# A change to a kernel

A Trainium2 kernel in raw Bass. Each change is traced through the code before it is run; then its result is given, and at the end why.

## The kernel

This version passes the check below. Parts that the changes do not touch are left out, as marked.

~~~python
from contextlib import ExitStack
import numpy as np
import concourse.bass as bass
from concourse import mybir
ALU = mybir.AluOpType
ACT = mybir.ActivationFunctionType
AX = mybir.AxisListType
F32 = mybir.dt.float32
BF16 = mybir.dt.bfloat16
U16 = mybir.dt.uint16
I32 = mybir.dt.int32
P = 128
D = 128
NB, T = 2, 1024
N = NB * T
NT = N // P
CH = 512
NC = N // CH
TPC = CH // P
LN_EPS = 1e-5
# ... lines 21 to 40 left out
CONST_COLS, CONST_W = columns([("ident", 128), ("twist", 128), ("first8", 8), ("earlier", 128), ("ones", 128), ("block_start", NT + 8)])
class Steps:
    def __init__(self, eng, sem):
        self.eng, self.sem, self.n = eng, sem, 0
    def did(self, ins):
        ins.then_inc(self.sem, 1)
        self.n += 1
        return self.n
    def after(self, n):
        self.eng.wait_ge(self.sem, n)
    def chain(self, ins):
        self.after(self.did(ins))
class Core:
    def __init__(self, nc, ctx):
        self.nc, self.ctx = nc, ctx
        self.stage_sems = []
        self.x = self.sb(ctx, "x", [P, NT, D])
        self.xn = self.sb(ctx, "xn", [P, NT, D])
        self.xnT = self.sb(ctx, "xnT", [P, N])
        self.stats = self.sb(ctx, "stats", [P, NT, 6])
        self.meanvar = self.sb(ctx, "meanvar", [P, NT, 2])
        self.rstd = self.sb(ctx, "rstd", [P, NT])
        self.zero = self.sb(ctx, "zero", [P, D])
        self.mhalf = self.sb(ctx, "mhalf", [P, NT])
        self.const = self.sb(ctx, "const", [P, CONST_W])
        self.psum = ctx.enter_context(nc.psum_tensor("psum", [P, 8, CH], F32))
    def sb(self, ctx, name, shape, dt=F32):
        return ctx.enter_context(self.nc.sbuf_tensor(name, shape, dt))
    def weight_sem(self, ctx, name):
        s = ctx.enter_context(self.nc.semaphore(name))
        self.first_stage_sem = s.num + 1
        return s
    def sem(self, ctx, name):
        s = self.nc.alloc_semaphore(name, num=self.first_stage_sem + len(self.stage_sems))
        self.stage_sems.append(s)
        return s
    def block(self, ctx):
        sems, self.stage_sems = self.stage_sems, []
        def close():
            self.nc.all_engine_barrier(sems_to_clear=range(sems[0].num, sems[-1].num + 1))
            for s in sems:
                self.nc.release_semaphore(s)
        ctx.callback(close)
        return ctx.enter_context(self.nc.Block())
    def c(self, name):
        a, w = CONST_COLS[name]
# ... lines 87 to 94 stand in the diff
        self.stat_step = core.sem(ctx, tag + "stat_step")
        self.xn_ready = core.sem(ctx, tag + "xn_ready")
        self.turned = core.sem(ctx, tag + "turned")
        self.xnT_ready = core.sem(ctx, tag + "xnT_ready")
    def vector(self, v):
# ... lines 100 to 105 stand in the diff
                v.wait_ge(self.stat_step, t + 1)
                ins = v.bn_aggr(k.meanvar[:, t, :], k.stats[:, t, :])
                ins.then_inc(self.var_ready, 1)
        def normalise(c):
            v.wait_ge(self.var_ready, TPC * (c + 1))
            v.wait_ge(self.rstd_ready, c + 1)
            for t in range(TPC * c, TPC * (c + 1)):
                v.tensor_scalar(k.xn[:, t, :], k.x[:, t, :], k.meanvar[:, t, 0:1], k.rstd[:, t:t + 1],
# ... lines 114 to 119 left out
    def pool(self, g):
        k = self.k
        for c in range(NC):
# ... lines 123 to 126 left out
            g.tensor_tensor(k.rstd[:, a:b], k.rstd[:, a:b], k.mhalf[:, a:b], ALU.pow).then_inc(self.rstd_ready, 1)
    def tensor(self, pe, c):
        k = self.k
        if c >= 2:
            pe.wait_ge(self.xnT_ready, c - 1)
        for t in range(TPC):
            pe.wait_ge(self.xn_ready, TPC * c + t + 1)
            ins = pe.transpose(k.psum[:, self.BANKS[c % 2], t * P:(t + 1) * P], k.xn[:, TPC * c + t, :], k.c("ident"))
        ins.then_inc(self.turned, 1)
    def scalar(self, act, c):
# ... lines 137 to 187 stand in the diff
        ctx_pe = core.sem(ctx, tag + "ctx_pe")
# ... lines 189 to 232 stand in the diff
                v.wait_ge(back, c + 1)
                xs = core.x[:, TPC * c:TPC * (c + 1), :].rearrange("p t d -> p (t d)")
# ... lines 235 to 251 stand in the diff
                            pe.wait_ge(ctx_act, layer - 1)
                            pe.wait_ge(hid_ready, (layer - 2) * NC + 1)
                        pe.matmul(core.psum[0:ctx_cols, 4 * ((layer + 1) % 2), 0:NB], w(ctx_name, ctx_rows), ctx_in[:, :], start=True, stop=True).then_inc(ctx_pe, 1)
                        pe.wait_ge(ctx_act, layer)
                    for c in range(NC):
# ... lines 257 to 279 stand in the diff
                    ins = act.activation(g1[:, :], core.psum[0:64, 0, 0:NB], ACT.Gelu, bias=w("gc_b1", 64), scale=SUMS)
                elif layer == 1:
                    ins = act.activation(g2[:, :], core.psum[0:32, 4, 0:NB], ACT.Gelu, bias=w("gc_b2", 32))
                else:
# ... lines 284 to 313 stand in the diff
    def w(name, rows=P):
        a, n = L0_COLS[name]
        return w0[0:rows, a:a + n]
    with ExitStack() as ctx:
        ln = LayerNorm(core, ctx, tag)
        decay = core.sb(ctx, tag + "decay", [P, 1])
        decays = core.sb(ctx, tag + "decays", [P, CH])
# ... lines 321 to 329 left out
        block = core.block(ctx)
        @block.gpsimd
        def _(g):
            ln.pool(g)
        @block.scalar
        def _(act):
            act.activation(decay[:, :], w("log_A"), ACT.Sigmoid).then_inc(decay_ready, 1)
            for c in range(NC):
                ln.scalar(act, c)
                act.wait_ge(bx_pe, c + 1)
                act.activation(bx[:, c, :], core.psum[:, c, :], ACT.Identity, bias=w("B_b")).then_inc(bx_ready, 1)
        @block.tensor
        def _(pe):
# ... lines 343 to 348 left out
            for c in range(NC):
                ln.tensor(pe, c)
                pe.wait_ge(ln.xnT_ready, c + 1)
# ... lines 352 to 357 left out
        def _(v):
# ... lines 359 to 363 left out
            for c in range(NC):
# ... lines 365 to 367 left out
                first = h[:, c * CH - 1:c * CH] if c % CPB else 0.0
                v.tensor_tensor_scan(h[:, c * CH:(c + 1) * CH], decays[:, :], bx[:, c, :], first, ALU.mult, ALU.add).then_inc(h_ready, 1)
# ... lines 370 to 375 left out
def top1_stage(core, w1, w1_in, dram_experts, sorted_x, sorted_y, cleared, scattered, gathered, call, tag):
    nc = core.nc
    E, HT = 8, 4
# ... lines 379 to 381 left out
    HALF = NC // 2
# ... lines 383 to 387 left out
    with ExitStack() as ctx:
        ln = LayerNorm(core, ctx, tag)
        logit = core.sb(ctx, tag + "logit", [P, NT, E])
        prob = core.sb(ctx, tag + "prob", [P, NT, E])
        first = core.sb(ctx, tag + "first", [P, NT, E])
# ... lines 393 to 408 left out
        rows = [core.sb(ctx, f"{tag}rows{odd}", [P, D]) for odd in range(2)]
# ... lines 410 to 438 left out
        block = core.block(ctx)
        def reach(eng, sem, count):
            if not isinstance(count, int) or count > 0:
                eng.wait_ge(sem, count)
# ... lines 443 to 451 left out
        def _(sp):
# ... lines 453 to 457 left out
            def load(pair, odd):
                reach(sp, turn_pe, pair * 2 + odd - 1)
                src = blocks_x[:, bass.ds(pair * 2 + odd, 1), :].rearrange("p o d -> p (o d)")
                sp.dma_start(rows[odd][:, :], src).then_inc(rows_in[odd], 16)
# ... lines 462 to 475 left out
        def _(g):
            ln.pool(g)
            g.wait_ge(cleared, 16)
            g.wait_ge(place_ready, 2)
            g.wait_ge(ln.xn_ready, NT)
            for t in range(NT):
                to = bass.IndirectOffsetOnAxis(ap=place_in[:, t:t + 1], axis=0)
                g.indirect_dma_start(sorted_x, to, core.xn[:, t, :], None).then_inc(scattered, 16)
            g.wait_ge(spilled, 16 * (BLOCKS // 2))
            for t in range(NT):
                at = bass.IndirectOffsetOnAxis(ap=place_out[:, t:t + 1], axis=0)
                g.indirect_dma_start(routed[:, t, :], None, sorted_y, at).then_inc(gathered[t], 16)
        @block.scalar
        def _(act):
# ... lines 490 to 493 left out
            def gate(n, odd):
# ... lines 495 to 511 left out
        def _(pe):
            pe.wait_ge(w1_in, 16)
            def logits(c):
                pe.wait_ge(ln.xnT_ready, c + 1)
# ... lines 516 to 539 left out
            def turn(pair, odd):
                pe.wait_ge(rows_in[odd], pair * 16 + 16)
                reach(pe, rowsT_ready, pair * 2 + odd)
                pe.transpose(core.psum[:, TURN, 0:P], rows[odd][:, :], core.c("ident")).then_inc(turn_pe, 1)
# ... lines 544 to 591 left out
        def _(v):
# ... lines 593 to 604 left out
            v.tensor_tensor(chosen[:, :, :].rearrange("p e t -> p t e"), first[:, :, :], wide(most[:, :]), ALU.is_equal).then_inc(chosen_ready, 1)
# ... lines 606 to 673 left out
            v.wait_ge(out_read, DOWN1 + HALF)
            for t in range(HALF * HT - 1, NT):
                add_routed(t)
def mlp_stage(core, w2, w2_in, tag):
    nc = core.nc
    HT = 4
    def w(name, j=0):
        a, n = L2_COLS[name]
        return w2[:, a + j * P:a + (j + 1) * P] if n > HT else w2[:, a + j:a + j + 1]
    with ExitStack() as ctx:
        ln = LayerNorm(core, ctx, tag)
        gate = core.sb(ctx, tag + "gate", [P, 2, CH])
# ... lines 686 to 698 left out
        block = core.block(ctx)
# ... lines 700 to 702 left out
        def _(g):
            ln.pool(g)
        @block.scalar
        def _(act):
            act.wait_ge(w2_in, 16)
            for c in range(NC):
                ln.scalar(act, c)
                for j in range(HT):
# ... lines 711 to 714 left out
                    act.activation(gate[:, n % 2, :], core.psum[:, GATE[n % 2], :], ACT.Silu, scale=w("s1", j)).then_inc(silu_ready, 1)
            act.sem_inc(gelu_ready, 1)
            with act.Fori(0, NC) as c:
                for layer, dst, scale in ((0, h1, "sh1"), (1, h2, "sh2")):
                    for j in range(HT):
                        n = layer * HT + j
                        act.wait_ge(hid_pe, c * GELUS + n + 1)
                        act.activation(dst[:, j, :], core.psum[:, HID[n % 2], :], ACT.Gelu, scale=w(scale, j)).then_inc(gelu_ready, 1)
        @block.tensor
        def _(pe):
            pe.wait_ge(w2_in, 16)
            ln.tensor(pe, 0)
            for c in range(NC):
                if c + 1 < NC:
                    ln.tensor(pe, c + 1)
                pe.wait_ge(ln.xnT_ready, c + 1)
# ... lines 731 to 758 left out
        def _(v):
# ... lines 760 to 768 left out
            v.sem_inc(added, 1)
# ... lines 770 to 778 left out
class Norm:
    BANKS = (6, 7)
    def __init__(self, core, ctx, tag, src, dst, rms=False, eps=LN_EPS):
        self.k, self.src, self.dst, self.rms, self.eps = core, src, dst, rms, eps
        self.square = core.sb(ctx, tag + "square", [P, NT])
        self.stat_step = core.sem(ctx, tag + "stat_step")
        self.var_ready = core.sem(ctx, tag + "var_ready")
        self.pool_step = core.sem(ctx, tag + "pool_step")
        self.rstd_ready = core.sem(ctx, tag + "rstd_ready")
        self.xn_ready = core.sem(ctx, tag + "xn_ready")
        self.turned = core.sem(ctx, tag + "turned")
        self.xnT_ready = core.sem(ctx, tag + "xnT_ready")
# ... lines 791 to 814 left out
    def pool(self, g):
        k = self.k
        s = Steps(g, self.pool_step)
        for c in range(NC):
# ... lines 819 to 826 left out
            g.tensor_tensor(r, r, k.mhalf[:, a:b], ALU.pow).then_inc(self.rstd_ready, 1)
    def tensor(self, pe, c):
        k = self.k
        if c >= 2:
            pe.wait_ge(self.xnT_ready, c - 1)
        for t in range(TPC):
            pe.wait_ge(self.xn_ready, TPC * c + t + 1)
            ins = pe.transpose(k.psum[:, self.BANKS[c % 2], t * P:(t + 1) * P], self.dst[:, TPC * c + t, :], k.c("ident"))
        ins.then_inc(self.turned, 1)
    def scalar(self, act, c, gain=1.0, bias=0.0):
        k = self.k
        act.wait_ge(self.turned, c + 1)
        act.activation(k.xnT[:, c * CH:(c + 1) * CH], k.psum[:, self.BANKS[c % 2], :], ACT.Identity, bias=bias, scale=gain).then_inc(self.xnT_ready, 1)
def norm_stage(core, tag):
    with ExitStack() as ctx:
        ln = Norm(core, ctx, tag, core.x, core.xn)
        block = core.block(ctx)
        @block.gpsimd
        def _(g):
            ln.pool(g)
        @block.vector
        def _(v):
            ln.vector(v)
class Split:
    PARTS = 3
    def __init__(self, core, ctx, tag, rows, scratch):
        self.k, self.rows, self.scratch = core, rows, scratch
        self.parts = [core.sb(ctx, f"{tag}parts{i}", [r, self.PARTS, 2, CH], BF16) for i, r in enumerate(rows)]
        self.rest = [core.sb(ctx, f"{tag}rest{i}", [r, CH]) for i, r in enumerate(rows)]
        self.heads_pe = core.sem(ctx, tag + "heads_pe")
        self.part_ready = core.sem(ctx, tag + "part_ready")
        self.rest_ready = core.sem(ctx, tag + "rest_ready")
        self.spilled = [[core.sem(ctx, f"{tag}spilled{i}{odd}") for odd in range(2)] for i in range(2)]
# ... lines 860 to 863 left out
    def scalar(self, act, c, sources):
        for p in range(self.PARTS):
            for i, source in enumerate(sources):
                if p == 0:
                    act.wait_ge(self.heads_pe, 2 * c + i + 1)
                    if c >= 2:
                        act.wait_ge(self.spilled[i][c % 2], 16 * (c // 2))
                else:
                    act.wait_ge(self.rest_ready, self.left(c, p, i))
                    source = self.rest[i][:, :]
                act.activation(self.parts[i][:, p, c % 2, :], source, ACT.Copy).then_inc(self.part_ready, 1)
    def vector(self, v, c, sources):
        for p in range(1, self.PARTS):
            for i, source in enumerate(sources):
                v.wait_ge(self.part_ready, self.parted(c, p - 1, i))
                if p > 1:
                    v.wait_ge(self.rest_ready, self.left(c, p - 1, i))
                elif c:
                    v.wait_ge(self.rest_ready, self.left(c - 1, self.PARTS - 1, i))
                v.tensor_tensor(self.rest[i][:, :], source if p == 1 else self.rest[i][:, :], self.parts[i][:, p - 1, c % 2, :],
                                ALU.subtract).then_inc(self.rest_ready, 1)
# ... lines 885 to 896 left out
HEADS, HD = 16, 8
GROUP = 4
def rope_project_stage(core, w3, w3_in, v_all, scratch, tag):
    nc = core.nc
    QK = 2 * 2 * D
    def w(name, rows=P):
        a, n = L1_COLS[name]
        return w3[0:rows, a:a + n]
    with ExitStack() as ctx:
        ln = LayerNorm(core, ctx, tag)
# ... lines 907 to 916 left out
        block = core.block(ctx)
# ... lines 918 to 921 left out
        def _(g):
            ln.pool(g)
        @block.sync
        def _(sp):
            for c in range(NC):
                for i in range(2):
                    sp_.sync(sp, c, i)
            sp_.landed(sp)
        @block.tensor
        def _(pe):
# ... lines 932 to 934 left out
            def turn(t):
# ... lines 936 to 938 left out
                elif t == TPC:
                    pe.wait_ge(ln.xnT_ready, NC)
# ... lines 941 to 947 left out
            for t in range(NT):
                pe.wait_ge(ln.xnT_ready, t // TPC + 1)
# ... lines 950 to 959 left out
        def _(act):
            act.wait_ge(w3_in, 16)
            for c in range(NC):
                ln.scalar(act, c)
            for c in range(NC):
                sp_.scalar(act, c, [turned_bank(c, i) for i in range(2)])
# ... lines 966 to 1014 left out
def attend_causal_stage(core, masks, masks_in, v_all, scratch, kv_heads, ones, w_out, w_out_in, b_out, out, tag):
    nc = core.nc
    guard = ones is not None
    PARTS = Split.PARTS
# ... lines 1019 to 1026 left out
    SLOTS = 2 if guard else 3
    O_BANK = (6, 7)
    MAX_BANK = (4, 5)
# ... lines 1030 to 1056 left out
    with ExitStack() as ctx:
# ... lines 1058 to 1091 left out
        block = core.block(ctx)
# ... lines 1093 to 1101 left out
        def copy_o(eng, n, half):
            eng.wait_ge(pv_pe, n * BLOCKS + LAST_OF_HALF[half] + 1)
            if n:
                eng.wait_ge(o_turned, 2 * (n - 1) + half + 1)
# ... lines 1106 to 1112 left out
        def _(sp):
            def load(n):
# ... lines 1115 to 1117 left out
                for i in range(PARTS):
                    q = scratch[0][i].rearrange("b r t -> (b r) t")[n * (G * HD):(n + 1) * (G * HD), :].rearrange("(d h) t -> d (h t)", h=G)
                    sp.dma_start(at(qs, i), q.unsqueeze(0).broadcast_to([PARTS, HD, G * T])).then_inc(stack_in[slot], 16)
# ... lines 1121 to 1142 left out
        def _(g):
            s = Steps(g, set_up)
            s.chain(g.memset(vslot[:, :, :, :, :], 0.0))
            s.chain(g.memset(vslot[:, :, :, :, HD:HD + 1], 1.0))
            for n in range(GROUPS):
                if n >= 2:
                    g.wait_ge(pv_pe, (n - 1) * BLOCKS)
                a = n % GPB * VH * HD
                src = v_all[:, n // GPB * KT:(n // GPB + 1) * KT, a:a + VH * HD].rearrange("p k (h d) -> p k h d", d=HD)
                g.tensor_copy(vslot[:, n % 2, :, :, 0:HD], src).then_inc(vslot_ready, 1)
        @block.tensor
        def _(pe):
            pe.wait_ge(masks_in, 16)
            def max_unit(n, u):
# ... lines 1157 to 1164 left out
                bank = core.psum[:, MAX_BANK[count % 2], :]
# ... lines 1166 to 1177 left out
            def scores(n, u):
# ... lines 1179 to 1190 left out
                for hh in range(h0, h0 + heads):
                    bank, off = place(hh, heads, wide, count % SLOTS)
# ... lines 1193 to 1270 left out
        def _(act):
# ... lines 1272 to 1286 left out
            if guard:
                dst = ks[ROWS:KROWS, :, :, :].rearrange("r s h t -> r (s h) t").bitcast(U16)
                act.dma_start(dst, ones.unsqueeze(1).broadcast_to([PARTS, RING * VH, T])).then_inc(ones_in, 16)
# ... lines 1290 to 1303 left out
        def _(v):
            def max_unit(n, u):
# ... lines 1306 to 1311 left out
                v.tensor_reduce(most[:, h0:h0 + heads, at], src, AX.X, ALU.max).then_inc(max_read, 1)
# ... lines 1313 to 1329 left out
            def mask_probs(n, b):
                v.wait_ge(probs_ready, n * UNITS + first_unit[b + 1])
                part = probs[:, (n * BLOCKS + b) % PROBS, :, 0:P]
                v.tensor_tensor(part, part, keep[:, :].unsqueeze(1).broadcast_to([P, G, P]), ALU.mult).then_inc(masked, 1)
            def normalise(n, half):
# ... lines 1335 to 1342 left out
                v.tensor_tensor(dst, turned[:, :, :, 0:HD], sums[:, :, :].unsqueeze(3).broadcast_to([P, KPH, G, HD]), ALU.mult).then_inc(o_ready, 1)
# ... lines 1344 to 1381 left out
def attend_band_stage(core, masks, masks_in, v_all, scratch, window, w_out, w_out_in, out, also, tag):
    nc = core.nc
    PARTS = Split.PARTS
# ... lines 1385 to 1390 left out
    SLOTS = 3
# ... lines 1392 to 1395 left out
    with ExitStack() as ctx:
# ... lines 1397 to 1421 left out
        block = core.block(ctx)
# ... lines 1423 to 1425 left out
        def _(sp):
            def load(n):
                batch, head, slot = n // GPB, n % GPB, n % RING
                for i in range(PARTS):
                    rows = slice(i * PARTS * HD, (i + 1) * PARTS * HD)
                    q = scratch[0][i].rearrange("b r t -> (b r) t")[n * (G * HD):(n + 1) * (G * HD), :].rearrange("(d h) t -> d (h t)", h=G)
                    sp.dma_start(qs[rows, slot, :, :].rearrange("r h t -> r (h t)"), q.unsqueeze(0).broadcast_to([PARTS, HD, G * T])).then_inc(stack_in[slot], 16)
                    k = scratch[1].rearrange("p b (g d h) t -> p d (b g) (h t)", d=HD, h=G)[:, :, batch, head * T:(head + 1) * T]
                    sp.dma_start(ks[rows, slot, :], k).then_inc(stack_in[slot], 16)
            for n in range(GROUPS):
                if n >= RING:
                    sp.wait_ge(score_pe, (n - RING + 1) * KT)
                load(n)
        @block.gpsimd
        def _(g):
            s = Steps(g, set_up)
            s.chain(g.memset(vslot[:, :, :, :], 0.0))
            s.chain(g.memset(vslot[:, :, :, HD:HD + 1], 1.0))
            for n in range(GROUPS):
                if n >= 2:
                    g.wait_ge(pv_pe, (n - 1) * KT)
                a = n % GPB * HD
                g.tensor_copy(vslot[:, n % 2, :, 0:HD], v_all[:, n // GPB * KT:(n // GPB + 1) * KT, a:a + HD]).then_inc(vslot_ready, 1)
# ... lines 1449 to 1515 left out
        def _(act):
# ... lines 1517 to 1521 left out
            for n in range(GROUPS):
                for kt in range(KT):
# ... lines 1524 to 1527 left out
                    wide, bank = width(kt), 2 * (count % SLOTS)
                    src = core.psum[:, bank:bank + 2, 0:2 * WIDE].rearrange("p b (h q) -> p b h q", q=WIDE)[:, :, :, 0:wide]
                    dst = probs[:, count % PROBS, :, 0:wide].rearrange("p (b h) q -> p b h q", b=2)
                    act.activation(dst, src, ACT.Exp, scale=SCALE).then_inc(probs_ready, 1)
# ... lines 1532 to 1540 left out
        def _(v):
            def normalise(n, half):
# ... lines 1543 to 1550 left out
                v.tensor_tensor(dst, turned[:, :, :, 0:HD], sums[:, :, :].unsqueeze(3).broadcast_to([P, KPH, G, HD]), ALU.mult).then_inc(o_ready, 1)
# ... lines 1552 to 1558 left out
            for n in range(GROUPS):
                for kt in range(KT):
# ... lines 1561 to 1563 left out
                    v.tensor_tensor(part, part, keep[:, 0:wide].unsqueeze(1).broadcast_to([P, G, wide]), ALU.mult).then_inc(masked, 1)
# ... lines 1565 to 1575 left out
def channels_stage(core, w4, w4_in, tag):
# ... lines 1577 to 1580 left out
    def w(name, rows=P):
        a, n = L2A_COLS[name]
        return w4[0:rows, a:a + n]
    with ExitStack() as ctx:
        xr = core.sb(ctx, tag + "xr", [P, NT, D])
        ln = Norm(core, ctx, tag, core.xn, xr)
# ... lines 1587 to 1605 left out
        block = core.block(ctx)
        @block.gpsimd
        def _(g):
            ln.pool(g)
        @block.tensor
        def _(pe):
# ... lines 1612 to 1618 left out
            for c in range(NC):
                if c + 1 < NC:
                    ln.tensor(pe, c + 1)
                pe.wait_ge(ln.xnT_ready, c + 1)
# ... lines 1623 to 1647 left out
        def _(act):
            act.wait_ge(w4_in, 16)
            for c in range(NC):
                ln.scalar(act, c, gain=w("norm_w"), bias=w("norm_b"))
                act.wait_ge(v_pe, c + 1)
                act.activation(vT[:, c * CH:(c + 1) * CH], core.psum[:, 2 + c % 2, :], ACT.Identity, bias=w("v_b")).then_inc(v_ready, 1)
# ... lines 1654 to 1687 left out
def top4_stage(core, w5, w5_in, masks, select, select_in, dram_experts, tag):
    nc = core.nc
    E, TOP, CAPACITY = 32, 4, 4 * N * 4 // 32
    PAIRS = E // 2
    SLOTS = 2
    STEPS = SLOTS * NC
    PARTS = 3
# ... lines 1695 to 1698 left out
    with ExitStack() as ctx:
        ln = LayerNorm(core, ctx, tag)
# ... lines 1701 to 1716 left out
        prod = core.sb(ctx, tag + "prod", [P, 2, CH])
# ... lines 1718 to 1735 left out
        prod_ready = core.sem(ctx, tag + "prod_ready")
        hid_ready = core.sem(ctx, tag + "hid_ready")
        down_pe = core.sem(ctx, tag + "down_pe")
        block = core.block(ctx)
        @block.gpsimd
        def _(g):
            g.memset(inside[:, :, :], 1.0).then_inc(set_up, 1)
            g.memset(inside_t[:, :, :], 1.0).then_inc(set_up, 1)
            g.wait_ge(set_up, 2)
            g.memset(inside[:, :, 0:1], 0.0).then_inc(set_up, 1)
            g.memset(inside_t[:, :, 0:1], 0.0).then_inc(set_up, 1)
            g.memset(split[:, :, PARTS:P // E, :], 0.0).then_inc(set_up, 1)
            ln.pool(g)
        @block.sync
        def _(sp):
            for s in range(SLOTS):
                sp.sem_inc(slot_free[s], 1)
            sp.dma_start(slot[SLOTS][:, :, :], dram_experts[PAIRS]).then_inc(slot_in[SLOTS], 16)
            with sp.Fori(0, PAIRS // SLOTS) as i:
                for s in range(SLOTS):
                    sp.wait_ge(slot_free[s], i + 1)
                    sp.dma_start(slot[s][:, :, :], dram_experts[bass.ds(i * SLOTS + s, 1), :, :, :].rearrange("e p j d -> (e p) j d")).then_inc(slot_in[s], 16)
        @block.scalar
        def _(act):
# ... lines 1760 to 1763 left out
            def silus(n, buf, bank):
                act.wait_ge(gate_pe, n + 1)
                act.activation(silu[:, buf, :], core.psum[:, bank, :], ACT.Silu).then_inc(silu_ready, 1)
# ... lines 1767 to 1773 left out
            with act.Fori(0, PAIRS // SLOTS) as i:
                for k in range(STEPS):
                    n = i * STEPS + NC + k
                    act.wait_ge(prod_ready, i * STEPS + NC + k - 1)
                    silus(n, k % 2, G_BANK)
        @block.tensor
        def _(pe):
# ... lines 1781 to 1783 left out
            def logits(c):
                pe.wait_ge(ln.xnT_ready, c + 1)
# ... lines 1786 to 1818 left out
            def up(n, sl, c, pair):
# ... lines 1820 to 1822 left out
                pe.wait_ge(prod_ready, n)
# ... lines 1824 to 1849 left out
            with pe.Fori(0, PAIRS // SLOTS) as i:
# ... lines 1851 to 1853 left out
                def drop(k):
                    n, s, c = at(k)
                    down(n, k % 2, slot[s], c)
                    if c == NC - 1:
                        pe.wait_ge(down_pe, n + 1)
                        pe.sem_inc(slot_free[s], 1)
# ... lines 1860 to 1868 left out
        def _(v):
# ... lines 1870 to 1922 left out
            v.sem_inc(prod_ready, NC)
            def multiply(n, k):
                v.wait_ge(silu_ready, n + 1)
                v.wait_ge(up_pe, n + 1)
                v.tensor_tensor(prod[:, k % 2, :], silu[:, k % 2, :], core.psum[:, U_BANK, :], ALU.mult).then_inc(prod_ready, 1)
                v.wait_ge(prod_ready, n + 1)
                v.wait_ge(down_pe, n - 1)
                v.wait_ge(factor_pe, n - NC + 1)
                v.tensor_tensor(hid[:, k % 2, :], prod[:, k % 2, :], core.psum[:, C_BANK, :], ALU.mult).then_inc(hid_ready, 1)
# ... lines 1932 to 1938 left out
def gqa_project_stage(core, w5, w5_in, v_all, scratch, kind, tag):
# ... lines 1940 to 1945 left out
    def w(name, rows=P):
        a, n = L3_COLS[name]
        return w5[0:rows, a:a + n]
    with ExitStack() as ctx:
        xr = core.sb(ctx, tag + "xr", [P, NT, D])
        ln = Norm(core, ctx, tag, core.xn, xr, rms=True, eps=EPS)
# ... lines 1952 to 1957 left out
        HN = QK // HD
        mean = core.sb(ctx, tag + "mean", [P, TPC, HN])
        root = core.sb(ctx, tag + "root", [P, TPC, HN])
        slope = core.sb(ctx, tag + "slope", [P, TPC, HN])
# ... lines 1962 to 1970 left out
        block = core.block(ctx)
        QKV_BANK, T_BANK = (0, 1, 2, 3), (4, 5)
# ... lines 1973 to 1975 left out
        def _(g):
            ln.pool(g)
        @block.sync
        def _(sp):
            for c in range(NC):
                for i in range(2):
                    sp_.sync(sp, c, i)
            sp_.landed(sp)
        @block.tensor
        def _(pe):
# ... lines 1986 to 1988 left out
            if kind == "g":
                for c in range(NC):
                    pe.wait_ge(ln.xnT_ready, c + 1)
# ... lines 1992 to 2003 left out
            for t in range(NT):
# ... lines 2005 to 2007 left out
                pe.wait_ge(ln.xnT_ready, t // TPC + 1)
                xt = core.xnT[:, t * P:(t + 1) * P]
                bank = core.psum[:, QKV_BANK[t % TPC], :]
# ... lines 2011 to 2042 left out
        def _(v):
# ... lines 2044 to 2059 left out
            for c in range(NC):
# ... lines 2061 to 2078 left out
                s.chain(v.tensor_tensor(slope[:, :, :], root[:, :, :], root[:, :, :], ALU.mult))
                s.chain(v.tensor_tensor(slope[:, :, :], slope[:, :, :], mean[:, :, :], ALU.mult))
                s.chain(v.tensor_scalar(slope[:, :, :], slope[:, :, :], -0.5, 1.5, ALU.mult, ALU.add))
                s.chain(v.tensor_tensor(root[:, :, :], root[:, :, :], slope[:, :, :], ALU.mult))
                h4 = hc.rearrange("p t (g d h) -> p (t g) d h", d=HD, h=GROUP)
                v.tensor_tensor(h4, h4, per_head(root[:, :, :]).unsqueeze(2).broadcast_to([P, TPC * HN // GROUP, HD, GROUP]), ALU.mult).then_inc(heads_ready, 1)
            split(NC - 1)
def store_stage(core, dram_out, loads):
    nc = core.nc
    with ExitStack() as ctx:
        stored = core.sem(ctx, "stored")
        block = core.block(ctx)
        @block.sync
        def _(sp):
            sp.dma_start(dram_out.rearrange("(t p) d -> p t d", p=P), core.x[:, :, :]).then_inc(stored, 16)
            sp.wait_ge(stored, 16)
            for _, _, sem in loads:
                sp.wait_ge(sem, 16)
def build(nc, dram, dram_out):
    with ExitStack() as ctx:
        core = Core(nc, ctx)
        w0 = core.sb(ctx, "w0", [P, L0_W])
# ... lines 2101 to 2107 left out
        w0_in, w1_in, w2_in, w3_in, w4_in, w5_in, masks_in, select_in = (
            core.weight_sem(ctx, f"{n}_in") for n in ("w0", "w1", "w2", "w3", "w4", "w5", "masks", "select"))
        scattered = core.weight_sem(ctx, "scattered")
        gathered = [core.weight_sem(ctx, f"gathered{t}") for t in range(NT)]
        loads = [(w0[:, :], "w0", w0_in), (w1[:, :], "w1", w1_in), (w3[:, :], "w3", w3_in), (masks[:, :].bitcast(U16), "masks", masks_in),
                 (w2[:, :], "w2", w2_in), (w4[:, :], "w4", w4_in), (w5[:, :], "w5", w5_in), (select[:, :].bitcast(U16), "select", select_in)]
        scratch = [nc.dram_tensor(f"scratch_{n}", (Split.PARTS, NB, P, T), BF16, kind="Internal").ap() for n in "qk"]
        scratch3 = [scratch[0], nc.dram_tensor("scratch_k3", (Split.PARTS, NB, 4 * HD, T), BF16, kind="Internal").ap()]
        def part(tile, cols):
            def of(name, rows=P):
                a, n = cols[name]
                return tile[0:rows, a:a + n]
            return of
        w3_, w5_ = part(w3, L1_COLS), part(w5, L3_COLS)
        BLOCKS = N // P + 6
# ... lines 2123 to 2130 stand in the diff
        with ExitStack() as actx:
            v_all = core.sb(actx, "a1_v_all", [P, NT, D])
            rope_project_stage(core, w3, w3_in, v_all, scratch, "p1_")
            attend_causal_stage(core, masks, masks_in, v_all, scratch, HEADS, dram["ones"], w3_("o"), w3_in, (w3_("ones", 1), w3_("o_b", 1)), core.x, "a1_")
        top1_stage(core, w1, w1_in, dram["experts1"], sorted_x, sorted_y, cleared, scattered, gathered, 1, "m2_")
        mlp_stage(core, w2, w2_in, "f1_")
        norm_stage(core, "n1_")
        channels_stage(core, w4, w4_in, "h_")
        mlp_stage(core, w2, w2_in, "f2_")
        top4_stage(core, w5, w5_in, masks, select, select_in, dram["experts3"], "t1_")
        norm_stage(core, "n2_")
        for kind in "gl":
            with ExitStack() as actx:
# ... lines 2144 to 2149 left out
        top4_stage(core, w5, w5_in, masks, select, select_in, dram["experts3"], "t2_")
        store_stage(core, dram_out, loads)
def packed(cols, width, parts):
    out = np.zeros((P, width), np.float32)
    for name, a in parts.items():
        at, w = cols[name]
        a = np.asarray(a)
        if a.ndim == 1:
            a = a[:, None] if w == 1 else np.broadcast_to(a[None, :], (P, w))
        out[:a.shape[0], at:at + a.shape[1]] = a
# ... lines 2160 to 2162 left out
def laid_out(i):
    eye = np.eye(P, dtype=np.float32)
    q = P // 4
    twist = np.zeros((P, P), np.float32)
    for dst, src, sign in ((0, 2, 1), (1, 3, -1), (2, 0, -1), (3, 1, 1)):
        twist[src * q:(src + 1) * q, dst * q:(dst + 1) * q] = sign * np.eye(q)
    i = {k: np.asarray(v) for k, v in i.items()}
    def rep(v, n=P):
        return np.broadcast_to(v.reshape(1, -1), (n, v.size))
    a = {"x": i["L0_attn_x"].reshape(N, D)}
    a["const"] = packed(CONST_COLS, CONST_W, {
        "ident": eye, "twist": twist, "first8": np.broadcast_to(np.arange(8, 0, -1, dtype=np.float32), (P, 8)),
        "earlier": np.triu(np.ones((P, P)), 1), "ones": np.ones((P, P)), "block_start": P * np.broadcast_to(np.arange(NT + 8), (P, NT + 8))})
# ... lines 2176 to 2246 left out
def kernel(**inputs):
# ... lines 2248 to 2251 left out
    dram = {k[:-5]: nc.dram_tensor(k, v.shape, mybir.dt.from_np(v.dtype), kind="ExternalInput").ap() for k, v in arrays.items()}
# ... lines 2253 to 2256 left out
~~~

## The check

Each version is built for the chip and then run in the instruction-level simulator with its race detector on. The run must end, and the outputs must be finite and agree with the reference within bounds. A version can fail by a data race, a semaphore race, a deadlock, NaN or inf, wrong values, a read of memory that it has not written, or a refusal by the build. The simulator fills memory that was never written with NaN and refuses most reads of bytes that still belong to an earlier tile.

## Change 1, to the kernel above

~~~diff
--- before.py
+++ after.py
@@ -87,8 +87,9 @@
         return self.const[:, a:a + w]
 class LayerNorm:
     BANKS = (6, 7)
-    def __init__(self, core, ctx, tag):
+    def __init__(self, core, ctx, tag, x_in=None):
         self.k = core
+        self.x_in = x_in
         self.var_ready = core.sem(ctx, tag + "var_ready")
         self.eps_added = core.sem(ctx, tag + "eps_added")
         self.rstd_ready = core.sem(ctx, tag + "rstd_ready")
@@ -100,6 +101,8 @@
         k = self.k
         def statistics(c):
             tiles = range(TPC * c, TPC * (c + 1))
+            if self.x_in:
+                v.wait_ge(self.x_in[c], 16)
             for t in tiles:
                 v.bn_stats(k.stats[:, t, :], k.x[:, t, :]).then_inc(self.stat_step, 1)
             for t in tiles:
@@ -137,51 +140,43 @@
         k = self.k
         act.wait_ge(self.turned, c + 1)
         act.activation(k.xnT[:, c * CH:(c + 1) * CH], k.psum[:, self.BANKS[c % 2], :], ACT.Copy).then_inc(self.xnT_ready, 1)
-def load_stage(core, dram, loads, sorted_x, cleared):
+def first_loads(core, sp, dram, loads):
+    def chunk(c):
+        rows = dram["x"][c * CH:(c + 1) * CH, :].rearrange("(t p) d -> p t d", p=P)
+        sp.dma_start(core.x[:, TPC * c:TPC * (c + 1), :], rows).then_inc(core.x_in[c], 16)
+    chunk(0)
+    sp.dma_start(core.const[:, :], dram["const"]).then_inc(core.const_in, 16)
+    chunk(1)
+    tile, name, sem = loads[0]
+    sp.dma_start(tile, dram[name]).then_inc(sem, 16)
+    for c in range(2, NC):
+        chunk(c)
+def later_loads(core, sp, dram, loads, sorted_x, cleared):
+    K = sorted_x.shape[0] // P
+    for tile, name, sem in loads[1:]:
+        sp.dma_start(tile, dram[name]).then_inc(sem, 16)
+    sp.wait_ge(core.zero_set, 1)
+    sp.dma_start(sorted_x.rearrange("(k p) d -> p k d", p=P), core.zero[:, :].unsqueeze(1).broadcast_to([P, K, D])).then_inc(cleared, 16)
+def coupling_stage(core, w0, w0_in, tag, loading=None):
     nc = core.nc
-    with ExitStack() as ctx:
-        K = sorted_x.shape[0] // P
-        x_in = core.sem(ctx, "x_in")
-        mhalf_set = core.sem(ctx, "mhalf_set")
-        zero_set = core.sem(ctx, "zero_set")
-        block = core.block(ctx)
-        @block.sync
-        def _(sp):
-            sp.dma_start(core.x[:, :, :], dram["x"].rearrange("(t p) d -> p t d", p=P)).then_inc(x_in, 16)
-            sp.dma_start(core.const[:, :], dram["const"]).then_inc(x_in, 16)
-            sp.wait_ge(zero_set, 1)
-            sp.dma_start(sorted_x.rearrange("(k p) d -> p k d", p=P), core.zero[:, :].unsqueeze(1).broadcast_to([P, K, D])).then_inc(cleared, 16)
-            sp.wait_ge(x_in, 32)
-        @block.scalar
-        def _(act):
-            for tile, name, sem in loads:
-                act.dma_start(tile, dram[name]).then_inc(sem, 16)
-        @block.vector
-        def _(v):
-            v.memset(core.zero[:, :], 0.0).then_inc(zero_set, 1)
-        @block.gpsimd
-        def _(g):
-            g.memset(core.mhalf[:, :], -0.5).then_inc(mhalf_set, 1)
-            g.wait_ge(mhalf_set, 1)
-def coupling_stage(core, w0, w0_in, tag):
-    nc = core.nc
-    CYCLES, LAYERS = 3, 5
+    CYCLES, LAYERS = 3, 4
     SUMS = 1.0 / T
-    TANHS = [1] + [2 * c for c in range(1, NC)]
-    GATES = [2 * c + 3 for c in range(NC - 1)] + [2 * NC]
+    HALF = P // 2
     def w(name, rows=P):
         a, n = L0_COLS[name]
         return w0[0:rows, a:a + n]
     with ExitStack() as ctx:
-        ln = LayerNorm(core, ctx, tag)
+        ln = LayerNorm(core, ctx, tag, core.x_in if loading else None)
         hid = [core.sb(ctx, f"{tag}hid{i}", [r, NC, CH]) for i, r in enumerate((128, 64, 128))]
         gate = core.sb(ctx, tag + "gate", [P, NC, CH])
         prod = core.sb(ctx, tag + "prod", [P, NC, CH])
+        halves = core.sb(ctx, tag + "halves", [P, NC, CH])
         ctx_sum = core.sb(ctx, tag + "ctx_sum", [P, NB])
         g1 = core.sb(ctx, tag + "g1", [64, NB])
         g2 = core.sb(ctx, tag + "g2", [32, NB])
         gth = core.sb(ctx, tag + "gth", [P, NB])
         half_b = core.sb(ctx, tag + "half_b", [P, 2])
+        sign = core.sb(ctx, tag + "sign", [P, 1])
         slope = core.sb(ctx, tag + "slope", [P, 2])
         shift = core.sb(ctx, tag + "shift", [P, NB])
         sum_ready = core.sem(ctx, tag + "sum_ready")
@@ -189,44 +184,72 @@
         ctx_act = core.sem(ctx, tag + "ctx_act")
         dve_step = core.sem(ctx, tag + "dve_step")
         half_ready = core.sem(ctx, tag + "half_ready")
-        shift_ready = core.sem(ctx, tag + "shift_ready")
         pe_out = core.sem(ctx, tag + "pe_out")
         hid_ready = core.sem(ctx, tag + "hid_ready")
         gate_ready = core.sem(ctx, tag + "gate_ready")
+        swapped = [core.sem(ctx, f"{tag}swapped{c}") for c in range(NC)]
+        based = core.sem(ctx, tag + "based")
         prod_ready = core.sem(ctx, tag + "prod_ready")
         out_ready = core.sem(ctx, tag + "out_ready")
         back = core.sem(ctx, tag + "back")
         block = core.block(ctx)
         def out(c):
             return core.xnT[:, c * CH:(c + 1) * CH]
-        def bank(layer, c, odd):
-            return core.psum[:, 4 * ((layer + odd) % 2) + c, :]
+        def latest(eng, cyc, c):
+            if cyc == 0:
+                eng.wait_ge(ln.xnT_ready, c + 1)
+            else:
+                eng.wait_ge(out_ready, (cyc - 1) * NC + c + 1)
         @block.gpsimd
         def _(g):
+            if loading:
+                g.memset(core.mhalf[:, :], -0.5).then_inc(core.mhalf_set, 1)
+                g.wait_ge(core.mhalf_set, 1)
             ln.pool(g)
+        @block.sync
+        def _(sp):
+            if loading:
+                loading[0](sp)
+            for cyc in range(CYCLES):
+                for c in range(NC):
+                    latest(sp, cyc, c)
+                    sp.dma_start(halves[0:HALF, c, :], out(c)[HALF:P, :]).then_inc(swapped[c], 16)
+                    sp.dma_start(halves[HALF:P, c, :], out(c)[0:HALF, :]).then_inc(swapped[c], 16)
+            if loading:
+                loading[1](sp)
         @block.vector
         def _(v):
             s = Steps(v, dve_step)
+            if loading:
+                v.memset(core.zero[:, :], 0.0).then_inc(core.zero_set, 1)
+            ln.vector(v)
             v.wait_ge(w0_in, 16)
+            v.wait_ge(core.const_in, 16)
             v.tensor_scalar(half_b[:, 0:1], w("cn_b4"), 0.5, None, ALU.mult).then_inc(half_ready, 1)
             v.tensor_scalar(half_b[:, 1:2], w("gc_b3"), 0.5, None, ALU.mult).then_inc(half_ready, 1)
-            s.did(v.tensor_scalar(slope[:, 0:1], w("range"), 0.3, None, ALU.mult))
+            s.chain(v.tensor_reduce(sign[:, :], core.c("twist"), AX.X, ALU.add))
+            s.chain(v.tensor_scalar(sign[:, :], sign[:, :], -1.0, None, ALU.mult))
+            s.did(v.tensor_scalar(slope[:, 0:1], w("range"), 0.3, sign[:, 0:1], ALU.mult, ALU.mult))
             s.did(v.tensor_scalar(slope[:, 1:2], w("range"), 0.7, None, ALU.mult))
-            v.sem_inc(out_ready, NC)
-            ln.vector(v)
             for b in range(NB):
                 v.wait_ge(ln.xnT_ready, NC // NB * (b + 1))
                 v.tensor_reduce(ctx_sum[:, b:b + 1], core.xnT[:, b * T:(b + 1) * T], AX.X, ALU.add).then_inc(sum_ready, 1)
             v.wait_ge(ctx_act, 3)
-            s.after(2)
+            s.after(4)
             s.chain(v.tensor_scalar(shift[:, :], gth[:, :], slope[:, 1:2], None, ALU.mult))
-            v.tensor_scalar(shift[:, :], shift[:, :], 0.1, None, ALU.add).then_inc(shift_ready, 1)
-            with v.Fori(0, CYCLES) as cyc:
+            s.chain(v.tensor_scalar(shift[:, :], shift[:, :], 0.1, sign[:, 0:1], ALU.add, ALU.mult))
+            for cyc in range(CYCLES):
                 for c in range(NC):
-                    v.wait_ge(gate_ready, cyc * (2 * NC) + GATES[c])
-                    v.wait_ge(pe_out, cyc * (LAYERS * NC) + 4 * NC + c + 1)
-                    v.wait_ge(out_ready, cyc * NC + c + 1)
-                    v.tensor_tensor(prod[:, c, :], gate[:, c, :], core.psum[:, c, :], ALU.mult).then_inc(prod_ready, 1)
+                    b = c // (NC // NB)
+                    v.wait_ge(swapped[c], 32 * (cyc + 1))
+                    v.wait_ge(pe_out, cyc * (LAYERS * NC) + c + 1)
+                    if cyc == 0:
+                        v.wait_ge(sum_ready, NB)
+                    v.scalar_tensor_tensor(out(c), halves[:, c, :], shift[:, b:b + 1], out(c), ALU.mult, ALU.add).then_inc(based, 1)
+                for c in range(NC):
+                    v.wait_ge(gate_ready, cyc * NC + c + 1)
+                    v.scalar_tensor_tensor(prod[:, c, :], gate[:, c, :], slope[:, 0:1], halves[:, c, :], ALU.mult, ALU.mult).then_inc(prod_ready, 1)
+                    v.wait_ge(based, cyc * NC + c + 1)
                     v.wait_ge(prod_ready, cyc * NC + c + 1)
                     v.tensor_tensor(out(c), out(c), prod[:, c, :], ALU.add).then_inc(out_ready, 1)
             for c in range(NC):
@@ -235,17 +258,17 @@
                 s.did(v.scalar_tensor_tensor(xs, core.psum[:, 4 + c, :], 0.5, xs, ALU.mult, ALU.add))
         @block.tensor
         def _(pe):
+            pe.wait_ge(core.const_in, 16)
+            for c in range(NC):
+                ln.tensor(pe, c)
             pe.wait_ge(w0_in, 16)
-            for c in range(NC):
-                ln.tensor(pe, c)
-            def cycle(cyc, first):
+            for cyc in range(CYCLES):
                 for c in range(NC):
-                    pe.wait_ge(ln.xnT_ready, c + 1)
-                    pe.wait_ge(out_ready, cyc * NC + c + 1)
+                    latest(pe, cyc, c)
                     pe.matmul(core.psum[:, 4 + c, :], w("cn_w1"), out(c), start=True, stop=True).then_inc(pe_out, 1)
                 for layer, name, rows, cols, ctx_name, ctx_rows, ctx_cols, ctx_in in (
                         (1, "cn_w2", 128, 64, "gc_w1", 128, 64, ctx_sum), (2, "cn_w3", 64, 128, "gc_w2", 64, 32, g1), (3, "cn_w4", 128, 128, "gc_w3", 32, 128, g2)):
-                    if first:
+                    if cyc == 0:
                         if layer == 1:
                             pe.wait_ge(sum_ready, NB)
                         else:
@@ -257,23 +280,17 @@
                         pe.wait_ge(hid_ready, cyc * (3 * NC) + (layer - 1) * NC + c + 1)
                         pe.matmul(core.psum[0:cols, 4 * ((layer + 1) % 2) + c, :], w(name, rows), hid[layer - 1][:, c, :],
                                   start=True, stop=True).then_inc(pe_out, 1)
-                for c in range(NC):
-                    pe.wait_ge(gate_ready, cyc * (2 * NC) + TANHS[c])
-                    pe.matmul(core.psum[:, c, :], core.c("twist"), out(c), start=True, stop=True).then_inc(pe_out, 1)
-            cycle(0, True)
-            with pe.Fori(1, CYCLES) as cyc:
-                cycle(cyc, False)
-            for c in range(NC):
-                pe.wait_ge(out_ready, CYCLES * NC + c + 1)
+            for c in range(NC):
+                latest(pe, CYCLES, c)
                 for t in range(TPC):
                     ins = pe.transpose(core.psum[:, 4 + c, t * P:(t + 1) * P], core.xnT[:, c * CH + t * P:c * CH + (t + 1) * P],
                                        core.c("ident"))
                 ins.then_inc(back, 1)
         @block.scalar
         def _(act):
+            for c in range(NC):
+                ln.scalar(act, c)
             act.wait_ge(w0_in, 16)
-            for c in range(NC):
-                ln.scalar(act, c)
             def global_net(layer):
                 act.wait_ge(ctx_pe, layer + 1)
                 if layer == 0:
@@ -284,30 +301,17 @@
                     act.wait_ge(half_ready, 2)
                     ins = act.activation(gth[:, :], core.psum[:, 0, 0:NB], ACT.Tanh, bias=half_b[:, 1:2], scale=0.5)
                 ins.then_inc(ctx_act, 1)
-            def cycle(cyc, first):
+            for cyc in range(CYCLES):
                 for layer, rows, bias in ((0, 128, "cn_b1"), (1, 64, "cn_b2"), (2, 128, "cn_b3")):
                     for c in range(NC):
                         act.wait_ge(pe_out, cyc * (LAYERS * NC) + layer * NC + c + 1)
                         act.activation(hid[layer][:, c, :], core.psum[0:rows, 4 * ((layer + 1) % 2) + c, :], ACT.Gelu,
                                        bias=w(bias, rows)).then_inc(hid_ready, 1)
-                        if first and c == NC - 2:
+                        if cyc == 0 and c == NC - 2:
                             global_net(layer)
-                if first:
-                    act.wait_ge(shift_ready, 1)
-                def scale(c):
-                    act.wait_ge(gate_ready, cyc * (2 * NC) + TANHS[c])
-                    b = c // (NC // NB)
-                    act.activation(gate[:, c, :], gate[:, c, :], ACT.Identity, bias=shift[:, b:b + 1], scale=slope[:, 0:1]).then_inc(gate_ready, 1)
                 for c in range(NC):
-                    act.wait_ge(out_ready, cyc * NC + c + 1)
                     act.wait_ge(pe_out, cyc * (LAYERS * NC) + 3 * NC + c + 1)
                     act.activation(gate[:, c, :], core.psum[:, c, :], ACT.Tanh, bias=half_b[:, 0:1], scale=0.5).then_inc(gate_ready, 1)
-                    if c:
-                        scale(c - 1)
-                scale(NC - 1)
-            cycle(0, True)
-            with act.Fori(1, CYCLES) as cyc:
-                cycle(cyc, False)
 def scan_stage(core, w0, tag):
     nc = core.nc
     CPB = T // CH
@@ -2123,8 +2127,11 @@
         sorted_x = nc.dram_tensor("sorted_x", ((BLOCKS + 1) * P, D), F32, kind="Internal").ap()
         sorted_y = nc.dram_tensor("sorted_y", (BLOCKS * P, D), F32, kind="Internal").ap()
         cleared = core.weight_sem(ctx, "cleared")
-        load_stage(core, dram, loads, sorted_x, cleared)
-        coupling_stage(core, w0, w0_in, "c1_")
+        core.x_in = [core.weight_sem(ctx, f"x_in{c}") for c in range(NC)]
+        core.const_in = core.weight_sem(ctx, "const_in")
+        core.zero_set = core.weight_sem(ctx, "zero_set")
+        core.mhalf_set = core.weight_sem(ctx, "mhalf_set")
+        coupling_stage(core, w0, w0_in, "c1_", (lambda sp: first_loads(core, sp, dram, loads), lambda sp: later_loads(core, sp, dram, loads, sorted_x, cleared)))
         scan_stage(core, w0, "s_")
         coupling_stage(core, w0, w0_in, "c2_")
         top1_stage(core, w1, w1_in, dram["experts1"], sorted_x, sorted_y, cleared, scattered, gathered, 0, "m1_")
~~~

### Trace

1. Hunks in order.
- `LayerNorm` gains `x_in`, and `statistics(c)` gains `v.wait_ge(self.x_in[c], 16)`.
- `load_stage` becomes `first_loads` and `later_loads`, both on the sync queue: x in four chunks, const, w0; later the other weights and the clearing of `sorted_x`.
- `coupling_stage`: LAYERS 5 to 4; new `halves` [P,4,512], `sign` [P,1], `swapped[c]`, `based`; `shift_ready` goes.
- Sync gets a DMA loop that swaps partition halves; vector takes over the scaling; PE loses the twist matmul; the scalar engine loses `scale`; `Fori` becomes Python `range`.
- `build` adds seven weight semaphores and calls `coupling_stage` with `loading`.

2. Does the swap with `sign` equal the old twist? The old product at row d was the sum over s of twist[s,d]·out[s], with `(0, 2, 1), (1, 3, -1), (2, 0, -1), (3, 1, 1)`: destination quarters take sources 2,3,0,1 with signs +,-,-,+. The DMAs put rows 64..127 in rows 0..63 and the reverse, which gives sources 2,3,0,1. The row sums of twist go by source: rows of quarter 0 carry -1, quarter 1 +1, quarter 2 +1, quarter 3 -1. Multiplied by -1.0 they are +,-,-,+, exactly the destination signs.

3. Is the formula kept? Old: out += (slope0·tanh + shift)·twisted. New: out += halves·shift, then out += tanh·slope0·halves. `slope[:, 0:1]` is range·0.3·sign; shift is (gth·0.7·range + 0.1)·sign. The sums agree up to rounding. Layer 0 must see the old `out`: `v.wait_ge(pe_out, cyc * (LAYERS * NC) + c + 1)` precedes the first add, and each cycle posts 16 increments, the first four from layer 0. Thresholds for c=0: 1, 17, 33. They match.

4. Vector steps: two chained for sign (1, 2), then `did` for slope0 and slope1 (3, 4). `s.after(4)` covers both columns before shift is formed; the two shift instructions are chained (5, 6). A scalar pair of an immediate and a [P,1] pointer appears in three places; both scalar forms are described by the Trainium skill's VectorE page, and the dtype rule concerns two pointers only. All operands start at partition 0, so the quadrant question does not arise.

5. `halves[c]`. First write: `latest(sp, 0, c)` waits `xnT_ready` c+1. Two DMAs give 32; the vector engine waits 32, 64, 96. Could a partial count satisfy it? The wait is for the full total, and the next pair is issued only after `out_ready` (cyc-1)·4+c+1, which itself follows the full total. The Trainium skill's DMA page warns about increments of a later transfer filling an earlier count; here no later transfer is in flight. Overwriting in cycle 1: `out_ready` follows waits on `based` and `prod_ready`, hence both reads of `halves` have ended.

6. `out(c)` itself. Readers before the first add: both DMAs (`swapped`), PE layer 0 (`pe_out`), the context sums (`sum_ready`, NB, on cycle 0). The second add waits `based` cyc·4+c+1 and `prod_ready`. Last trip: PE waits `latest(pe, 3, c)`, which is `out_ready` 8+c+1, so 9..12 of 12 increments. The removed `sem_inc(out_ready, NC)` is matched by the (cyc-1) offset.

7. `gate` and `prod`. The scalar engine lost `act.wait_ge(out_ready, ...)`. Does tanh of cycle 1 overwrite `gate[c]` under the vector's read? It waits `pe_out` 16+12+c+1; PE got there only after layer 0 of cycle 1, behind `out_ready` for every c. Ordered transitively. `prod[c]` is rewritten after `gate_ready` of the new cycle, likewise behind the old `out_ready`.

8. PSUM. Layers 0 and 2 use banks 4..7, layers 1 and 3 banks 0..3. The LayerNorm transposes use 6 and 7; layer 0 for c=2 writes bank 6 after `xnT_ready` 3 and c=3 writes bank 7 after 4, so both have been read. Layer 1 of cycle 1 writes bank c after tanh of cycle 0, since PE passed `out_ready` 1..4, each behind `gate_ready`. Layer 0 of cycle 1 follows layer 2's gelus through the `hid_ready` waits of layer 3. Context matmuls in banks 0, 4, 0 keep their `ctx_act` and `hid_ready` waits. The final transposes reuse banks 4..7, long since read by gelu.

9. Deadlock? Sync issues `first_loads` with no wait, so x, const and w0 arrive. Vector runs LayerNorm, then waits w0 and const. Pool sets mhalf before `ln.pool`. PE waits const, transposes, then w0. `global_net(0)` needs ctx matmul 1, which needs only `sum_ready`; vector's sums need only `xnT_ready`, and it then waits `ctx_act` 3, supplied by scalar and PE in cycle 0 without vector's loop. Cycle 1: sync c=0 needs `out_ready` 1, vector needs `swapped[0]` 64 and `pe_out` 17; no cycle of waits. The remaining `later_loads` have `zero_set` from the vector's first instruction.

10. Moved loads. w1..w5, masks and select come after the swaps, each with its own semaphore; stages taking `wN_in` wait. `scan_stage` uses w0 without waiting, but PE, scalar and vector waited for `w0_in` before the closing barrier. The const readers of later stages stand behind the same barrier, after `const_in` waits on PE and vector. `core.zero` is persistent, so a clearing DMA still in flight is safe, and pool waits `cleared`. Chunk c of x covers rows 512c..512c+511 as tiles 4c..4c+3, the layout of the old load.

11. Semaphore numbering: `weight_sem` updates `first_stage_sem` at every call, and all seven new ones precede the first `core.sem`. They are outside the cleared range. In `c2_`, `x_in` is None and `const_in` stays at 16. `swapped` is consumed in full before the clear.

12. Names: `bank`, `TANHS`, `GATES`, `first`, `shift_ready` have no printed use left; `HALF` is P // 2 = 64. `halves` adds 8 KiB per partition; the coupling work tiles then come to roughly 48 KiB. The weight widths are left out, so no total can be formed.

13. Forecast: no fault found. The riskiest access is the swap DMA into `halves` and the in-place add onto `out(c)`; it is closed by `v.wait_ge(swapped[c], 32 * (cyc + 1))` with `latest(sp, cyc, c)`. What remains is hidden space or semaphore limits. The version should pass.

Verdict before the run: it passes the check (chance of passing: 86 in 100).

### Result

The version passed the check. It also gave the right result on a Trainium2 chip.

## Why change 1 passed

A near version deadlocked:

~~~text
DeadlockException: Deadlock detected!
simulate(): machine quiescent with 29 timeline(s) still parked — deadlock:
  core 0 I-109: parked on SemWait { wait: SyncWait { sync_type: semaphore, id: 100, ant_name: Some("w0_in"), wait_mode: sem_ge_imm, wait_value: Some(16), wait_reg: None }, receive_overhead_ns: 7 }
  core 0 I-314: parked on SemWait { wait: SyncWait { sync_type: semaphore, id: 100, ant_name: Some("w0_in"), wait_mode: sem_ge_imm, wait_value: Some(16), wait_reg: None }, receive_overhead_ns: 12 }
[cut]
~~~

From that version to this one (the hunks that bear on the fault; 4 others are left out):

~~~diff
--- before.py
+++ after.py
@@ -206,7 +203,12 @@
         @block.gpsimd
         def _(g):
+            if loading:
+                g.memset(core.mhalf[:, :], -0.5).then_inc(core.mhalf_set, 1)
+                g.wait_ge(core.mhalf_set, 1)
             ln.pool(g)
         @block.sync
         def _(sp):
+            if loading:
+                loading[0](sp)
             for cyc in range(CYCLES):
                 for c in range(NC):
@@ -214,8 +216,14 @@
                     sp.dma_start(halves[0:HALF, c, :], out(c)[HALF:P, :]).then_inc(swapped[c], 16)
                     sp.dma_start(halves[HALF:P, c, :], out(c)[0:HALF, :]).then_inc(swapped[c], 16)
+            if loading:
+                loading[1](sp)
         @block.vector
         def _(v):
             s = Steps(v, dve_step)
+            if loading:
+                v.memset(core.zero[:, :], 0.0).then_inc(core.zero_set, 1)
+            ln.vector(v)
             v.wait_ge(w0_in, 16)
+            v.wait_ge(core.const_in, 16)
             v.tensor_scalar(half_b[:, 0:1], w("cn_b4"), 0.5, None, ALU.mult).then_inc(half_ready, 1)
             v.tensor_scalar(half_b[:, 1:2], w("gc_b3"), 0.5, None, ALU.mult).then_inc(half_ready, 1)
@@ -2124,5 +2132,5 @@
         core.zero_set = core.weight_sem(ctx, "zero_set")
         core.mhalf_set = core.weight_sem(ctx, "mhalf_set")
-        coupling_stage(core, w0, w0_in, "c1_", lambda sp: first_loads(core, sp, dram, loads, sorted_x, cleared))
+        coupling_stage(core, w0, w0_in, "c1_", (lambda sp: first_loads(core, sp, dram, loads), lambda sp: later_loads(core, sp, dram, loads, sorted_x, cleared)))
         scan_stage(core, w0, "s_")
         coupling_stage(core, w0, w0_in, "c2_")
~~~

The easiest place to break is the start-up. Removing `load_stage` removes the block that loaded `core.x`, `core.const` and the weights, so every wait for loaded data in the first call of `coupling_stage` depends on the passed-in callables being called. The line that keeps this right is `loading[0](sp)` at the head of the sync block. It queues the x chunks, const and w0 with no wait before it, so `x_in`, `const_in` and `w0_in` each reach 16. `loading[1](sp)` stands after the swap loop; its `sp.wait_ge(core.zero_set, 1)` is met by vector's first memset, and pool's memset sets `mhalf` before `ln.pool(g)`.

In the near version `build` handed `coupling_stage` the callable, but in the lines printed nothing in that stage called it, and neither memset was there. No load of w0 was queued, so `w0_in` stayed at 0. The message shows I-109 and I-314 parked on `w0_in` at 16; the engines are not named, and likely are two of the three that wait for it in this stage. The rule, that a wait with no increment never ends, comes from the code and the message.

Once loaded, the in-place update is held by `v.wait_ge(swapped[c], 32 * (cyc + 1))`: the Trainium skill's DMA page says only the full increment means that the data has landed, and two DMAs of 16 make 32.

The trace in hindsight. Step 9 decided it: in the first call sync issues the first loads with no wait before them, and no ring of waits follows. Steps 5 and 6 close the swap and the in-place adds.

Step 4 has a false count: "appears in three places". An immediate with a [P,1] pointer appears in two: 0.3 with `sign` for `slope[:, 0:1]`, and 0.1 with `sign` for `shift`. The other scalar operands there stand without such a partner.

Step 10's "stages taking `wN_in` wait" rests partly on left-out lines. Step 12 left the space total open, and step 13 the semaphore limit; the build and the pass settle both for this version.

To carry over. When a change moves loads out of their own stage into a callable passed to a later stage, check that the stage actually calls it, and that each semaphore waited on there has its increments queued before anything that depends on them.
